# A change to a kernel

A Trainium2 kernel in raw Bass. Each change is traced through the code before it is run; then its result is given, and at the end why.

## The inputs

From the reference program:

~~~python
kernel_name = 'mk_audio_tower_d1_tok_audfeat768_r4_c40f69'
~~~

The reference program's inputs, by name, type and shape:

~~~text
x: float32 [64, 256, 192]
L0_tok_Wq: float32 [8, 16]
L0_tok_bq: float32 [8]
L0_tok_Wkv: float32 [16, 16]
L0_tok_bkv: float32 [8]
L0_attn_Wq: float32 [192, 768]
L0_attn_Wk: float32 [192, 192]
L0_attn_Wv: float32 [192, 192]
L0_attn_Wo: float32 [768, 192]
L0_ffn_in_weight: float32 [768, 192]
L0_ffn_in_bias: float32 [768]
L0_ffn_out_weight: float32 [768, 192]
~~~

## The kernel

This version passes the check below. Parts that the changes do not touch are left out, as marked.

~~~python
from contextlib import ExitStack
import numpy as np
import concourse.bass as bass
from concourse import mybir
ALU = mybir.AluOpType
ACT = mybir.ActivationFunctionType
F32 = mybir.dt.float32
F32R = mybir.dt.float32r
BF16 = mybir.dt.bfloat16
AX_X = mybir.AxisListType.X
P = 128
D = 192
D2 = D - P
DP = 2 * P
T = 16
T2 = T // 2
NH, NKV, HD = 12, 3, 64
REP = NH // NKV
DQ, DKV = NH * HD, NKV * HD
BANKW = 384
HALF = HD // 2
HID = 768
NM = HID // P
SCALE = float(np.float32((HD * 4 / 12) ** -0.5))
TOK_SCALE = float(np.float32(1.0) / np.sqrt(np.float32(D)))
EPS = 1e-5
NEG = -1e30
def const_tables():
    inv = (1.0 / np.power(np.float32(10000.0), np.arange(0, HD, 2, dtype=np.float32) / np.float32(HD))).astype(np.float32)
    fr = np.outer(np.arange(P, dtype=np.float32), inv).astype(np.float32)
    cos, sin = np.cos(fr).astype(np.float32), np.sin(fr).astype(np.float32)
    row = np.arange(P)
    blk = (row[:, None] // T2 == row[None, :] // T2)
    return {
        "ident": np.eye(P, dtype=np.float32),
        "rope_c": np.concatenate([cos, cos], 1),
        "rope_s": np.concatenate([sin, -sin], 1),
        "score_mask": np.where(blk, 0.0, NEG).astype(np.float32),
        "block_ones": (row[:, None] // T == np.arange(P // 2)[None, :] // T2).astype(np.float32),
        "head_sel": np.repeat(np.eye(NH, dtype=np.float32), P, axis=1),
    }
def program(nc, x, w_tok, b_tok, bq_row, w_att1, w_att2, wo, w_in1, w_in2, b_in, w_out,
            c_ident, c_rope_c, c_rope_s, c_mask, c_blk, c_sel, out):
    NSEQ = x.shape[0]
    NP = NSEQ // 2
    with ExitStack() as ctx:
        def sb(name, shape, dt=F32):
            return ctx.enter_context(nc.sbuf_tensor(name, shape, dt))
        def sem(name):
            return ctx.enter_context(nc.semaphore(name))
        RING = [ctx.enter_context(nc.psum_tensor(f"ring{a}", [P, 1536], F32)) for a in range(2)]
        B6 = ctx.enter_context(nc.psum_tensor("bank6", [P, 512], F32))
        B7 = ctx.enter_context(nc.psum_tensor("bank7", [P, 512], F32))
        ident, rope_c, rope_s = sb("ident", [P, P]), sb("rope_c", [P, HD]), sb("rope_s", [P, HD])
        smask, blk = sb("smask", [P, P]), sb("blk", [P, P // 2])
        sel_f, sel = sb("sel_f", [NH, NH * P]), sb("sel", [P, NH * P], BF16)
        half_neg = sb("half_neg", [P, 2])
        wrep = sb("wrep", [P, 3, T2])
        bd_qk, bd_v = sb("bd_qk", [P, P]), sb("bd_v", [P, P // 2])
        bqk_row, bias_rows = sb("bqk_row", [P, DP]), sb("bias_rows", [P, 2])
        bias_sc = sb("bias_sc", [P, 1])
        w_raw1, w_raw2 = sb("w_raw1", [P, 1152]), sb("w_raw2", [P, 1152])
        WH1, WL1, W2S = (sb(n, [P, 1152], F32R) for n in ("WH1", "WL1", "W2S"))
        wo_sb = sb("wo_sb", [P, NM, D])
        win_raw = sb("win_raw", [P, 2 * HID])
        FH1, FL1, F2S = (sb(n, [P, HID], F32R) for n in ("FH1", "FL1", "F2S"))
        b_hid, wout_sb = sb("b_hid", [P, NM]), sb("wout_sb", [P, NM, D])
        x_sb = sb("x_sb", [P, 2, 2, D])
        qkT1, qkT2 = sb("qkT1", [P, 2, DP]), sb("qkT2", [D2, 2, DP])
        t_s, t_e, t_a, t_aT = (sb(n, [P, 2, P]) for n in ("t_s", "t_e", "t_a", "t_aT"))
        t_max, t_neg, t_sum, t_rs = (sb(n, [P, 2]) for n in ("t_max", "t_neg", "t_sum", "t_rs"))
        t_v, h_next, h_cur = (sb(n, [P, 2, D]) for n in ("t_v", "h_next", "h_cur"))
        st1, mv1, ve1, rs1 = sb("st1", [P, 2, 6]), sb("mv1", [P, 2, 2]), sb("ve1", [P, 2]), sb("rs1", [P, 2])
        xn = sb("xn", [P, 2, DP])
        XH, XL = sb("XH", [P, 2, DP], F32R), sb("XL", [P, 2, DP], F32R)
        rot_c, rot_s = sb("rot_c", [P, 2, DQ + DKV]), sb("rot_s", [P, 2, DQ + DKV])
        q_tok, k_tok = sb("q_tok", [P, 2, DQ]), sb("k_tok", [P, 2, NKV, 2, HD])
        QH, QL = sb("QH", [P, 2, DQ], F32R), sb("QL", [P, 2, DQ], F32R)
        KH, KL = sb("KH", [P, 2, NKV, 2 * P], F32R), sb("KL", [P, 2, NKV, 2 * P], F32R)
        m_q, negmT = sb("m_q", [P, 2, NH]), sb("negmT", [P, 2, P], BF16)
        E = sb("E", [P, 2, NKV, 512])
        v1 = sb("v1", [P, 2, NKV, HD + 1])
        rden, O_sb, OT = sb("rden", [P, 2, 2, 6]), sb("O_sb", [P, 2, DQ]), sb("OT", [P, 2, DQ])
        h2 = sb("h2", [P, 2, D])
        st2, mv2, ve2, rs2 = sb("st2", [P, 2, 6]), sb("mv2", [P, 2, 2]), sb("ve2", [P, 2]), sb("rs2", [P, 2])
        hn = sb("hn", [P, 2, DP])
        HH, HL = sb("HH", [P, 2, 2, P], F32R), sb("HL", [P, 2, 2, P], F32R)
        G, out_sb = sb("G", [P, NM, 2 * P]), sb("out_sb", [P, 2, D])
        s_const, s_w1, s_w2, s_w3 = sem("s_const"), sem("s_w1"), sem("s_w2"), sem("s_w3")
        s_scaled, s_bd, s_split, s_zero, s_sel = (
            sem(n) for n in ("s_scaled", "s_bd", "s_split", "s_zero", "s_sel"))
        pool_passed, dve_passed = sem("pool_passed"), sem("dve_passed")
# ... lines 93 to 95 left out
        t_exp, t_rcp, t_norm = sem("t_exp"), sem("t_rcp"), sem("t_norm")
        aT_out, v_out, h_out = sem("aT_out"), sem("v_out"), sem("h_out")
        ln1_st, ln1_mv, ln1_ve, ln1_rs, xn_out = (
            sem(n) for n in ("ln1_st", "ln1_mv", "ln1_ve", "ln1_rs", "xn_out"))
        h_kept = sem("h_kept")
        xT_mm, XH_out, XL_out = sem("xT_mm"), sem("XH_out"), sem("XL_out")
        qkv_mm = sem("qkv_mm")
        rot_out = sem("rot_out")
        v1_out, q_out = sem("v1_out"), sem("q_out")
        qT_mm, QH_out, KH_out, QL_out = (sem(n) for n in ("qT_mm", "QH_out", "KH_out", "QL_out"))
        mx_mm, m_out, mT_mm, negm_out = (sem(n) for n in ("mx_mm", "m_out", "mT_mm", "negm_out"))
        st_mm, exp_out = sem("st_mm"), sem("exp_out")
        pv_mm, rden_out, O_out, oT_mm, OT_out = (sem(n) for n in ("pv_mm", "rden_out", "O_out", "oT_mm", "OT_out"))
        y_mm, h2_out = sem("y_mm"), sem("h2_out")
        ln2_st, ln2_mv, ln2_ve, ln2_rs, hn_out = (
            sem(n) for n in ("ln2_st", "ln2_mv", "ln2_ve", "ln2_rs", "hn_out"))
        hT_mm, HH_out, HL_out = sem("hT_mm"), sem("HH_out"), sem("HL_out")
        hid_mm = sem("hid_mm")
        gelu_out = sem("gelu_out")
        ffn_mm, res_out, stored = sem("ffn_mm"), sem("res_out"), sem("stored")
        x_dram = x.rearrange("s (i r) d -> s r i d", i=2)
        block = ctx.enter_context(nc.Block())
        def need(eng, s, value):
            if not isinstance(value, int) or value > 0:
                eng.wait_ge(s, value)
        def wait_apart(eng, passed, *waits):
            for s, v in waits:
                need(eng, s, v)
            eng.sem_inc(passed, 1)
        def run(eng, step):
# ... lines 126 to 128 left out
            with eng.Fori(2, NP - 1) as p:
                step(p, True, True, True)
            step(NP - 1, True, False, True)
            step(NP, False, False, True)
        @block.sync
        def _(sp):
            for dst, src in ((ident, c_ident), (blk, c_blk), (smask, c_mask), (rope_c, c_rope_c),
                             (rope_s, c_rope_s), (sel_f, c_sel)):
                sp.dma_start(dst[:], src).then_inc(s_const, 16)
            for dst, src in ((wrep[:].rearrange("p j s -> p (j s)"), w_tok), (bias_rows[:], b_tok),
                             (bqk_row[:, 0:P], bq_row)):
                sp.dma_start(dst, src).then_inc(s_w1, 16)
            def step(p, att, tok, ffn):
                if tok:
                    n = p + 1
                    need(sp, h_mm, n)
                    for a in range(2):
                        sp.dma_start(x_sb[:, :, a, :], x_dram[bass.ds(2 * n + a, 1)].rearrange("o r i d -> (o r) i d")
                                     ).then_inc(x_loaded, 16)
                if ffn:
                    n = p - 1
                    sp.wait_ge(res_out, n + 1)
                    sp.dma_start(out[bass.ds(2 * n, 2)].rearrange("a r d -> r a d"), out_sb[:]).then_inc(stored, 16)
            step(-1, False, True, False)
            step(0, True, True, False)
            step(1, True, True, True)
            with sp.Fori(2, NP - 1) as p:
                step(p, True, True, True)
            step(NP - 1, True, False, True)
            step(NP, False, False, True)
            sp.wait_ge(stored, 16 * NP)
        @block.scalar
        def _(act):
            for dst, src in ((w_raw1, w_att1), (w_raw2, w_att2)):
                act.dma_start(dst[:], src).then_inc(s_w2, 16)
            for dst, src in ((win_raw[:, 0:HID], w_in1), (win_raw[:, HID:2 * HID], w_in2), (b_hid[:], b_in),
                             (wo_sb[:], wo.rearrange("(m r) d -> r m d", r=P)),
                             (wout_sb[:], w_out.rearrange("(m r) d -> r m d", r=P))):
# ... lines 167 to 181 stand in the diff
                        act.wait_ge(hid_mm, 3 * (p - 1) + m // 2 + 1)
                        bank = (B7, B6, B7)[m // 2]
                        nc.scalar.activation(G[:, m, :], bank[:, (m % 2) * DP:(m % 2 + 1) * DP], ACT.Gelu,
                                             bias=b_hid[:, m:m + 1]).then_inc(gelu_out, 1)
# ... lines 186 to 215 stand in the diff
                    act.wait_ge(h_mm, n + 1)
# ... lines 217 to 226 stand in the diff
            nc.gpsimd.memset(half_neg[:], -0.5).then_inc(s_zero, 1)
            nc.gpsimd.memset(v1[:, :, :, HD:HD + 1], 1.0).then_inc(s_zero, 1)
            for zeroed in (KH[:], KL[:]):
# ... lines 230 to 245 stand in the diff
                            pool.wait_ge(rot_out, 6 * p + 3 * a + b + 1)
                            if b < 2:
                                c = slice(b * BANKW, (b + 1) * BANKW)
                                nc.gpsimd.tensor_tensor(q_tok[:, a, c], rot_c[:, a, c], rot_s[:, a, c],
                                                        ALU.add).then_inc(q_out, 1)
                            else:
                                c = slice(DQ, DQ + DKV)
# ... lines 253 to 282 stand in the diff
            dve.wait_ge(s_const, 16 * 6)
            dve.wait_ge(s_w1, 16 * 3)
            nc.vector.tensor_scalar(wrep[:, 0, :], wrep[:, 0, :], TOK_SCALE, None, ALU.mult).then_inc(s_scaled, 1)
            nc.vector.tensor_scalar(bias_sc[:], bias_rows[:, 0:1], TOK_SCALE, None, ALU.mult).then_inc(s_scaled, 1)
            nc.vector.tensor_scalar(bqk_row[:, 0:P], bqk_row[:, 0:P], TOK_SCALE, None, ALU.mult).then_inc(s_scaled, 1)
            nc.vector.memset(bqk_row[:, P:DP], 0.0).then_inc(s_scaled, 1)
            dve.wait_ge(s_scaled, 4)
            blk_v = blk[:].rearrange("p (b s) -> p b s", s=T2)
            for j, dst in ((0, bd_qk[:, 0:P // 2]), (1, bd_qk[:, P // 2:P]), (2, bd_v[:])):
                nc.vector.tensor_tensor(dst.rearrange("p (b s) -> p b s", s=T2), blk_v,
                                        wrep[:, j:j + 1, :].broadcast_to([P, 8, T2]), ALU.mult).then_inc(s_bd, 1)
            dve.wait_ge(s_zero, 6)
            nc.vector.tensor_copy(sel[0:NH], sel_f[:]).then_inc(s_sel, 1)
            dve.wait_ge(s_w2, 16 * 2)
            nc.vector.tensor_copy(WH1[:], w_raw1[:]).then_inc(s_split, 1)
            nc.vector.tensor_copy(W2S[:], w_raw2[:]).then_inc(s_split, 1)
            dve.wait_ge(s_split, 2)
            nc.vector.tensor_tensor(WL1[:], w_raw1[:], WH1[:].bitcast(F32), ALU.subtract).then_inc(s_split, 1)
            nc.vector.tensor_tensor(W2S[D2:P, :], w_raw2[D2:P, :], W2S[D2:P, :].bitcast(F32),
                                    ALU.subtract).then_inc(s_split, 1)
            dve.wait_ge(s_w3, 16 * 5)
            nc.vector.tensor_copy(FH1[:], win_raw[:, 0:HID]).then_inc(s_split, 1)
            nc.vector.tensor_copy(F2S[:], win_raw[:, HID:2 * HID]).then_inc(s_split, 1)
            dve.wait_ge(s_split, 6)
            nc.vector.tensor_tensor(FL1[:], win_raw[:, 0:HID], FH1[:].bitcast(F32), ALU.subtract).then_inc(s_split, 1)
            nc.vector.tensor_tensor(F2S[D2:P, :], win_raw[D2:P, HID:2 * HID], F2S[D2:P, :].bitcast(F32),
                                    ALU.subtract).then_inc(s_split, 1)
            def stats(src, st, mv, a, s_st, s_mv, done):
# ... lines 311 to 365 stand in the diff
                        dve.wait_ge(s_bd, 3)
                    nc.vector.tensor_tensor(qkT1[:], B6[:].rearrange("p (a c) -> p a c", a=2),
                                            bqk_row[:].rearrange("p (o c) -> p o c", o=1).broadcast_to([P, 2, DP]), ALU.add)
                    nc.vector.tensor_tensor(qkT2[:], B7[0:D2, :].rearrange("p (a c) -> p a c", a=2),
# ... lines 370 to 383 stand in the diff
                                            smask[:].rearrange("p (o c) -> p o c", o=1).broadcast_to([P, 2, P]),
# ... lines 385 to 414 stand in the diff
            def group(out_ap, terms):
                for i, (lhsT, rhs) in enumerate(terms):
                    last = nc.tensor.matmul(out_ap, lhsT, rhs, start=(i == 0), stop=(i == len(terms) - 1))
                return last
            pe.wait_ge(s_const, 16 * 6)
            pe.wait_ge(s_w3, 16 * 5)
            pe.wait_ge(s_split, 8)
            pe.wait_ge(s_bd, 3)
# ... lines 423 to 485 stand in the diff
                            nc.tensor.matmul(dst, x_sb[:, i, a, 0:P], bd_qk[:], start=True, stop=True)
# ... lines 487 to 502 stand in the diff
                        last = nc.tensor.matmul(B6[i * D2:(i + 1) * D2, 0:2 * D], bd_v[:],
                                                x_sb[:, i].rearrange("p a d -> p (a d)"), start=True, stop=True)
                    last.then_inc(v_mm, 1)
                    for a in range(2):
                        last = group(B7[:, a * P:(a + 1) * P], (
# ... lines 508 to 546 stand in the diff
                    for i in range(2):
                        nc.tensor.matmul(B6[i * D2:(i + 1) * D2, 0:2 * D], bd_qk[:, 0:P // 2],
                                         x_sb[:, i].rearrange("p a d -> p (a d)"), start=True, stop=False,
                                         skip_group_check=True)
                    for a in range(2):
                        last = nc.tensor.matmul(B6[:, a * D:(a + 1) * D], t_aT[:, a, :], t_v[:, a, :],
# ... lines 553 to 563 stand in the diff
                              [(OT[:, a, t * P:(t + 1) * P], wo_sb[:, t, :]) for t in range(6)]).then_inc(y_mm, 1)
            run(pe, step)
def laid_out(x, tok_Wq, tok_bq, tok_Wkv, tok_bkv, Wq, Wk, Wv, Wo, in_weight, in_bias, out_weight):
    w_att = np.concatenate([Wq, Wk, Wv], axis=1)
    w_in = in_weight.T
    return {
        "x": x,
        "w_tok": np.tile(np.concatenate([tok_Wq.T, tok_Wkv.T], axis=1), (P // T, 1)),
        "b_tok": np.tile(np.stack([tok_bq, tok_bkv], axis=1), (P // T2, 1)),
        "bq_row": np.tile(tok_bq[None, :], (P, P // T2)),
        "w_att1": w_att[0:P], "w_att2": np.concatenate([w_att[P:D], w_att[P:D]], axis=0),
        "wo": Wo,
        "w_in1": w_in[0:P], "w_in2": np.concatenate([w_in[P:D], w_in[P:D]], axis=0),
        "b_in": in_bias.reshape(NM, P).T,
        "w_out": out_weight,
    }
_INS = ["x", "L0_tok_Wq", "L0_tok_bq", "L0_tok_Wkv", "L0_tok_bkv", "L0_attn_Wq", "L0_attn_Wk", "L0_attn_Wv",
        "L0_attn_Wo", "L0_ffn_in_weight", "L0_ffn_in_bias", "L0_ffn_out_weight"]
def kernel(**inputs):
    import numpy as _np
    import concourse.bacc as _bacc
    from concourse import mybir as _mybir
    from concourse.bass_utils import run_bass_kernel_spmd as _run
# ... lines 587 to 597 left out
~~~

## The check

Each version is built for the chip and then run in the instruction-level simulator with its race detector on. The run must end, and the outputs must be finite and agree with the reference within bounds. A version can fail by a data race, a semaphore race, a deadlock, NaN or inf, wrong values, a read of memory that it has not written, or a refusal by the build. The simulator fills memory that was never written with NaN and refuses most reads of bytes that still belong to an earlier tile. The race detector takes semaphore waits and drains, with what follows from them, as order. Queue order serves between TensorE's matmuls and transposes, except in the row-tile case below; on another engine it does not order a compute instruction's write after an earlier compute instruction's read, whatever the distance. It also counts as data races, when nothing orders them, two engines on one PSUM bank and 32-partition quadrant, reads included; two matmuls from different row tiles of one tiling mode into one bank and quadrant; and two Pool instructions in which different Q7 cores both read or both write the same 16 partitions, the cores being counted from each operand's start partition. A wait on an engine's compute instruction covers its earlier compute instructions. Most reads of SBUF or PSUM bytes last written under another tensor's name are refused, padding included.

## Change 1, to the kernel above

~~~diff
--- before.py
+++ after.py
@@ -167,15 +167,9 @@
                 act.dma_start(dst, src).then_inc(s_w3, 16)
             def step(p, att, tok, ffn):
                 n = p + 1
-                if att:
-                    for a in range(2):
-                        act.wait_ge(xT_mm, 2 * p + a + 1)
-                        need(act, qkv_mm, 6 * (p - 1) + 3 * a + 3)
-                        nc.scalar.copy(XH[:, a, :], RING[a][:, 0:DP]).then_inc(XH_out, 1)
                 if ffn:
                     act.wait_ge(hT_mm, p)
                     nc.scalar.copy(HH[:].rearrange("p c a t -> p (c a t)"), B6[:]).then_inc(HH_out, 1)
-                if ffn:
                     if isinstance(p, int) and p == 1:
                         act.wait_ge(s_w3, 16 * 5)
                     for m in range(NM):
@@ -186,30 +180,33 @@
                 if att:
                     for a in range(2):
                         act.wait_ge(qT_mm, 2 * p + a + 1)
-                        need(act, st_mm, 6 * (p - 1) + 3 * a + 3)
+                        nc.scalar.copy(QH[:, a, :], RING[a][:, 0:DQ]).then_inc(QH_out, 1)
                         if isinstance(p, int) and p == 0 and a == 0:
                             act.wait_ge(s_zero, 6)
                         for k in range(2):
                             rows = slice(k * HD, (k + 1) * HD)
                             nc.scalar.copy(KH[rows, a, :, k * P:(k + 1) * P], RING[a][rows, 1024:1024 + 2 * DKV].rearrange(
                                 "p (g t) -> p g t", g=NKV)).then_inc(KH_out, 1)
-                        nc.scalar.copy(QH[:, a, :], RING[a][:, 0:DQ]).then_inc(QH_out, 1)
                 if tok:
                     act.wait_ge(v_mm, n + 1)
                     if isinstance(p, int) and p == -1:
                         act.wait_ge(s_w1, 16 * 3)
                     nc.scalar.activation(t_v[:], B6[:, 0:2 * D].rearrange("p (a d) -> p a d", a=2), ACT.Identity,
                                          bias=bias_rows[:, 1:2]).then_inc(v_out, 1)
+                def score_exp(a, g):
+                    act.wait_ge(st_mm, 6 * p + 3 * a + g + 1)
+                    nc.scalar.activation(E[:, a, g, :], RING[a][:, 512 * g:512 * (g + 1)], ACT.Exp,
+                                         scale=SCALE).then_inc(exp_out, 1)
+                if att:
+                    score_exp(0, 0)
+                if tok:
                     act.wait_ge(s_neg, n + 1)
                     for a in range(2):
                         nc.scalar.activation(t_e[:, a, :], t_s[:, a, :], ACT.Exp, bias=t_neg[:, a:a + 1],
                                              accum_out=t_sum[:, a:a + 1]).then_inc(t_exp, 1)
                 if att:
-                    for a in range(2):
-                        for g in range(NKV):
-                            act.wait_ge(st_mm, 6 * p + 3 * a + g + 1)
-                            nc.scalar.activation(E[:, a, g, :], RING[a][:, 512 * g:512 * (g + 1)], ACT.Exp,
-                                                 scale=SCALE).then_inc(exp_out, 1)
+                    for a, g in ((0, 1), (0, 2), (1, 0), (1, 1), (1, 2)):
+                        score_exp(a, g)
                 if tok:
                     act.wait_ge(aT_mm, n + 1)
                     nc.scalar.copy(t_aT[:].rearrange("p a c -> p (a c)"), B7[:, 0:DP]).then_inc(aT_out, 1)
@@ -217,10 +214,16 @@
                     need(act, h_kept, n)
                     nc.scalar.activation(h_next[:], B6[:, 0:2 * D].rearrange("p (a d) -> p a d", a=2), ACT.Identity,
                                          bias=bias_sc[:, 0:1]).then_inc(h_out, 1)
-                if att:
-                    for a in range(2):
-                        act.wait_ge(oT_mm, 2 * p + a + 1)
-                        nc.scalar.copy(OT[:, a, :], RING[a][:, 0:DQ]).then_inc(OT_out, 1)
+                def o_turned(a):
+                    act.wait_ge(oT_mm, 2 * p + a + 1)
+                    nc.scalar.copy(OT[:, a, :], RING[a][:, 0:DQ]).then_inc(OT_out, 1)
+                if att:
+                    o_turned(0)
+                if tok:
+                    act.wait_ge(xT_mm, n + 1)
+                    nc.scalar.copy(XH[:].rearrange("p a c -> p (a c)"), B7[:]).then_inc(XH_out, 1)
+                if att:
+                    o_turned(1)
             run(act, step)
         @block.gpsimd
         def _(pool):
@@ -230,16 +233,9 @@
                 nc.gpsimd.memset(zeroed.bitcast(F32), 0.0).then_inc(s_zero, 1)
             for zeroed in (negmT[:], sel[:]):
                 nc.gpsimd.memset(zeroed, 0.0).then_inc(s_zero, 1)
-            def normalise(src, mean_var, ve, rs, dst, a):
-                nc.gpsimd.tensor_scalar(dst[:, a, 0:D], src[:, a, :], mean_var[:, a, 0:1], rs[:, a:a + 1],
-                                        ALU.subtract, ALU.mult)
-                return nc.gpsimd.tensor_scalar(dst[:, a, D:DP], src[:, a, P:D], mean_var[:, a, 0:1], rs[:, a:a + 1],
-                                               ALU.subtract, ALU.mult)
             def step(p, att, tok, ffn):
                 n = p + 1
                 if att:
-                    wait_apart(pool, pool_passed, (h2_out, 2 * p))
-                    nc.gpsimd.tensor_copy(h_cur[:], h_next[:]).then_inc(h_kept, 1)
                     for a in range(2):
                         need(pool, qT_mm, 2 * (p - 1) + a + 1)
                         for b in range(3):
@@ -253,30 +249,22 @@
                                 kc, ks = (r[:, a, c].rearrange("p (g o d) -> p g o d", g=NKV, o=1)
                                           .broadcast_to([P, NKV, 2, HD]) for r in (rot_c, rot_s))
                                 nc.gpsimd.tensor_tensor(k_tok[:, a], kc, ks, ALU.add).then_inc(q_out, 1)
+                    wait_apart(pool, pool_passed, (h2_out, 2 * p))
+                    nc.gpsimd.tensor_copy(h_cur[:], h_next[:]).then_inc(h_kept, 1)
                 if tok:
                     wait_apart(pool, pool_passed, (s_max, n + 1))
                     nc.gpsimd.tensor_scalar(t_neg[:], t_max[:], -1.0, None, ALU.mult).then_inc(s_neg, 1)
-                    wait_apart(pool, pool_passed, (t_rcp, n + 1))
-                    for a in range(2):
-                        nc.gpsimd.tensor_scalar(t_a[:, a, :], t_e[:, a, :], t_rs[:, a:a + 1], None,
-                                                ALU.mult).then_inc(t_norm, 1)
                     wait_apart(pool, pool_passed, (ln1_mv, 2 * n + 2))
                     nc.gpsimd.tensor_scalar(ve1[:], mv1[:, :, 1], EPS, None, ALU.add).then_inc(ln1_ve, 1)
                     pool.wait_ge(ln1_ve, n + 1)
                     nc.gpsimd.tensor_tensor(rs1[:], ve1[:], half_neg[:], ALU.pow).then_inc(ln1_rs, 1)
-                    wait_apart(pool, pool_passed, (ln1_rs, n + 1), (xT_mm, 2 * n))
-                    for a in range(2):
-                        normalise(h_next, mv1, ve1, rs1, xn, a).then_inc(xn_out, 1)
-                if att:
-                    need(pool, hT_mm, p)
+                if att:
                     for a in range(2):
                         wait_apart(pool, pool_passed, (ln2_mv, 2 * p + a + 1))
                         nc.gpsimd.tensor_scalar(ve2[:, a:a + 1], mv2[:, a, 1:2], EPS, None, ALU.add).then_inc(ln2_ve, 1)
                         pool.wait_ge(ln2_ve, 2 * p + a + 1)
                         nc.gpsimd.tensor_tensor(rs2[:, a:a + 1], ve2[:, a:a + 1], half_neg[:, 0:1],
                                                 ALU.pow).then_inc(ln2_rs, 1)
-                        wait_apart(pool, pool_passed, (ln2_rs, 2 * p + a + 1))
-                        normalise(h2, mv2, ve2, rs2, hn, a).then_inc(hn_out, 1)
             run(pool, step)
         @block.vector
         def _(dve):
@@ -311,55 +299,78 @@
                 nc.vector.bn_stats(st[:, a, :], src[:, a, :]).then_inc(s_st, 1)
                 wait_apart(dve, dve_passed, (s_st, done))
                 nc.vector.bn_aggr(mv[:, a, :], st[:, a, :]).then_inc(s_mv, 1)
+            def normalise(src, mean_var, rs, dst, a):
+                nc.vector.tensor_scalar(dst[:, a, 0:D], src[:, a, :], mean_var[:, a, 0:1], rs[:, a:a + 1],
+                                        ALU.subtract, ALU.mult)
+                return nc.vector.tensor_scalar(dst[:, a, D:DP], src[:, a, P:D], mean_var[:, a, 0:1], rs[:, a:a + 1],
+                                               ALU.subtract, ALU.mult)
             def step(p, att, tok, ffn):
                 n = p + 1
-                if att:
-                    for a in range(2):
-                        dve.wait_ge(XH_out, 2 * p + a + 1)
-                        nc.vector.tensor_tensor(XL[:, a, :], RING[a][:, 0:DP], XH[:, a, :].bitcast(F32),
-                                                ALU.subtract).then_inc(XL_out, 1)
+                def rotate(a):
+                    need(dve, q_out, 6 * (p - 1) + 3 * a + 3)
+                    for b in range(3):
+                        heads = 6 if b < 2 else NKV
+                        src = RING[a][:, 512 * b:512 * b + heads * HD]
+                        c = slice(b * BANKW, b * BANKW + heads * HD)
+                        dve.wait_ge(qkv_mm, 6 * p + 3 * a + b + 1)
+                        cos = rope_c[:].rearrange("p (o d) -> p o d", o=1).broadcast_to([P, heads, HD])
+                        sin = rope_s[:].rearrange("p (o t d) -> p o t d", o=1, t=2).broadcast_to([P, heads, 2, HALF])
+                        nc.vector.tensor_tensor(rot_c[:, a, c].rearrange("p (h d) -> p h d", d=HD),
+                                                src.rearrange("p (h d) -> p h d", d=HD), cos, ALU.mult)
+                        nc.vector.tensor_tensor(rot_s[:, a, c].rearrange("p (h t d) -> p h t d", t=2, d=HALF),
+                                                src.rearrange("p (h t d) -> p h t d", t=2, d=HALF)[:, :, ::-1, :],
+                                                sin, ALU.mult).then_inc(rot_out, 1)
+                    need(dve, pv_mm, 2 * (p - 1) + a + 1)
+                    if isinstance(p, int) and p == 0 and a == 0:
+                        dve.wait_ge(s_zero, 6)
+                    nc.vector.tensor_copy(v1[:, a, :, 0:HD], RING[a][:, 1024 + DKV:1024 + 2 * DKV].rearrange(
+                        "p (g d) -> p g d", g=NKV)).then_inc(v1_out, 1)
+                def key_max(a):
+                    dve.wait_ge(mx_mm, 2 * p + a + 1)
+                    nc.vector.reduce_max(m_q[:, a, :], RING[a][:].rearrange("p (h k) -> p h k", k=P),
+                                         AX_X).then_inc(m_out, 1)
+                def minus_max(a):
+                    dve.wait_ge(mT_mm, 2 * p + a + 1)
+                    nc.vector.tensor_scalar(negmT[0:NH, a, :], RING[a][0:NH, 0:P], -1.0, None,
+                                            ALU.mult).then_inc(negm_out, 1)
+                def o_normalised(a):
+                    o_ps = RING[a][:, 0:1024].rearrange("p (b c) -> p b c", b=2)[:, :, 0:6 * (HD + 1)].rearrange(
+                        "p b (h e) -> p b h e", e=HD + 1)
+                    dve.wait_ge(pv_mm, 2 * p + a + 1)
+                    nc.vector.reciprocal(rden[:, a], o_ps[:, :, :, HD]).then_inc(rden_out, 1)
+                    dve.wait_ge(rden_out, 2 * p + a + 1)
+                    nc.vector.tensor_tensor(O_sb[:, a, :].rearrange("p (b h d) -> p b h d", b=2, h=6),
+                                            o_ps[:, :, :, 0:HD],
+                                            rden[:, a].rearrange("p b (h o) -> p b h o", o=1).broadcast_to([P, 2, 6, HD]),
+                                            ALU.mult).then_inc(O_out, 1)
+                if att:
+                    rotate(0)
                 if ffn:
                     dve.wait_ge(HH_out, p)
                     nc.vector.tensor_tensor(HL[:].rearrange("p c a t -> p (c a t)"), B6[:],
                                             HH[:].rearrange("p c a t -> p (c a t)").bitcast(F32),
                                             ALU.subtract).then_inc(HL_out, 1)
                 if att:
-                    for a in range(2):
-                        need(dve, q_out, 6 * (p - 1) + 3 * a + 3)
-                        for b in range(3):
-                            heads = 6 if b < 2 else NKV
-                            src = RING[a][:, 512 * b:512 * b + heads * HD]
-                            c = slice(b * BANKW, b * BANKW + heads * HD)
-                            dve.wait_ge(qkv_mm, 6 * p + 3 * a + b + 1)
-                            cos = rope_c[:].rearrange("p (o d) -> p o d", o=1).broadcast_to([P, heads, HD])
-                            sin = rope_s[:].rearrange("p (o t d) -> p o t d", o=1, t=2).broadcast_to([P, heads, 2, HALF])
-                            nc.vector.tensor_tensor(rot_c[:, a, c].rearrange("p (h d) -> p h d", d=HD),
-                                                    src.rearrange("p (h d) -> p h d", d=HD), cos, ALU.mult)
-                            nc.vector.tensor_tensor(rot_s[:, a, c].rearrange("p (h t d) -> p h t d", t=2, d=HALF),
-                                                    src.rearrange("p (h t d) -> p h t d", t=2, d=HALF)[:, :, ::-1, :],
-                                                    sin, ALU.mult).then_inc(rot_out, 1)
-                        need(dve, pv_mm, 2 * (p - 1) + a + 1)
-                        if isinstance(p, int) and p == 0 and a == 0:
-                            dve.wait_ge(s_zero, 6)
-                        nc.vector.tensor_copy(v1[:, a, :, 0:HD], RING[a][:, 1024 + DKV:1024 + 2 * DKV].rearrange(
-                            "p (g d) -> p g d", g=NKV)).then_inc(v1_out, 1)
-                    for a in range(2):
+                    rotate(1)
+                    for a in range(2):
+                        dve.wait_ge(QH_out, 2 * p + a + 1)
+                        nc.vector.tensor_tensor(QL[:, a, :], RING[a][:, 0:DQ], QH[:, a, :].bitcast(F32),
+                                                ALU.subtract)
                         dve.wait_ge(KH_out, 4 * p + 2 * a + 2)
-                        if isinstance(p, int) and p == 0 and a == 0:
-                            dve.wait_ge(s_zero, 6)
                         for k in range(2):
                             rows = slice(k * HD, (k + 1) * HD)
-                            nc.vector.tensor_tensor(KL[rows, a, :, k * P:(k + 1) * P],
-                                                    RING[a][rows, 1024:1024 + 2 * DKV].rearrange("p (g t) -> p g t", g=NKV),
-                                                    KH[rows, a, :, k * P:(k + 1) * P].bitcast(F32), ALU.subtract)
-                        dve.wait_ge(QH_out, 2 * p + a + 1)
-                        nc.vector.tensor_tensor(QL[:, a, :], RING[a][:, 0:DQ], QH[:, a, :].bitcast(F32),
-                                                ALU.subtract).then_inc(QL_out, 1)
+                            last = nc.vector.tensor_tensor(
+                                KL[rows, a, :, k * P:(k + 1) * P],
+                                RING[a][rows, 1024:1024 + 2 * DKV].rearrange("p (g t) -> p g t", g=NKV),
+                                KH[rows, a, :, k * P:(k + 1) * P].bitcast(F32), ALU.subtract)
+                        last.then_inc(QL_out, 1)
                 if ffn:
                     dve.wait_ge(ffn_mm, 2 * p)
                     need(dve, stored, 16 * (p - 1))
                     nc.vector.tensor_tensor(out_sb[:], B6[:, 0:2 * D].rearrange("p (a d) -> p a d", a=2), h2[:],
                                             ALU.add).then_inc(res_out, 1)
+                if att:
+                    key_max(0)
                 if tok:
                     dve.wait_ge(qkT_mm, n + 1)
                     if isinstance(p, int) and p == -1:
@@ -370,14 +381,8 @@
                                             bqk_row[0:D2, :].rearrange("p (o c) -> p o c", o=1).broadcast_to([D2, 2, DP]),
                                             ALU.add).then_inc(qkT_out, 1)
                 if att:
-                    for a in range(2):
-                        dve.wait_ge(mx_mm, 2 * p + a + 1)
-                        nc.vector.reduce_max(m_q[:, a, :], RING[a][:].rearrange("p (h k) -> p h k", k=P),
-                                             AX_X).then_inc(m_out, 1)
-                    for a in range(2):
-                        dve.wait_ge(mT_mm, 2 * p + a + 1)
-                        nc.vector.tensor_scalar(negmT[0:NH, a, :], RING[a][0:NH, 0:P], -1.0, None,
-                                                ALU.mult).then_inc(negm_out, 1)
+                    minus_max(0)
+                    key_max(1)
                 if tok:
                     dve.wait_ge(s_mm, n + 1)
                     nc.vector.tensor_tensor(t_s[:], B7[:, 0:DP].rearrange("p (a c) -> p a c", a=2),
@@ -385,30 +390,43 @@
                                             ALU.add).then_inc(s_masked, 1)
                     dve.wait_ge(s_masked, n + 1)
                     nc.vector.reduce_max(t_max[:], t_s[:], AX_X).then_inc(s_max, 1)
+                if att:
+                    minus_max(1)
+                if tok:
                     dve.wait_ge(t_exp, 2 * n + 2)
                     nc.vector.reciprocal(t_rs[:], t_sum[:]).then_inc(t_rcp, 1)
-                if att:
-                    for a in range(2):
-                        o_ps = RING[a][:, 0:1024].rearrange("p (b c) -> p b c", b=2)[:, :, 0:6 * (HD + 1)].rearrange(
-                            "p b (h e) -> p b h e", e=HD + 1)
-                        dve.wait_ge(pv_mm, 2 * p + a + 1)
-                        nc.vector.reciprocal(rden[:, a], o_ps[:, :, :, HD]).then_inc(rden_out, 1)
-                        dve.wait_ge(rden_out, 2 * p + a + 1)
-                        nc.vector.tensor_tensor(O_sb[:, a, :].rearrange("p (b h d) -> p b h d", b=2, h=6),
-                                                o_ps[:, :, :, 0:HD],
-                                                rden[:, a].rearrange("p b (h o) -> p b h o", o=1).broadcast_to([P, 2, 6, HD]),
-                                                ALU.mult).then_inc(O_out, 1)
+                    dve.wait_ge(t_rcp, n + 1)
+                    for a in range(2):
+                        nc.vector.tensor_scalar(t_a[:, a, :], t_e[:, a, :], t_rs[:, a:a + 1], None,
+                                                ALU.mult).then_inc(t_norm, 1)
+                if att:
+                    o_normalised(0)
                 if tok:
                     dve.wait_ge(h_out, n + 1)
                     for a in range(2):
                         stats(h_next, st1, mv1, a, ln1_st, ln1_mv, 2 * n + a + 1)
-                if att:
+                    dve.wait_ge(ln1_rs, n + 1)
+                    need(dve, xT_mm, n)
+                    for a in range(2):
+                        normalise(h_next, mv1, rs1, xn, a).then_inc(xn_out, 1)
+                if att:
+                    o_normalised(1)
+                if tok:
+                    dve.wait_ge(XH_out, n + 1)
+                    nc.vector.tensor_tensor(XL[:].rearrange("p a c -> p (a c)"), B7[:],
+                                            XH[:].rearrange("p a c -> p (a c)").bitcast(F32),
+                                            ALU.subtract).then_inc(XL_out, 1)
+                if att:
+                    dve.wait_ge(h_kept, p + 1)
                     for a in range(2):
                         dve.wait_ge(y_mm, 2 * p + a + 1)
                         nc.vector.tensor_tensor(h2[:, a, :], RING[a][:, 1024:1024 + D], h_cur[:, a, :],
                                                 ALU.add).then_inc(h2_out, 1)
                         dve.wait_ge(h2_out, 2 * p + a + 1)
                         stats(h2, st2, mv2, a, ln2_st, ln2_mv, 2 * p + a + 1)
+                        dve.wait_ge(ln2_rs, 2 * p + a + 1)
+                        need(dve, hT_mm, p)
+                        normalise(h2, mv2, rs2, hn, a).then_inc(hn_out, 1)
             run(dve, step)
         @block.tensor
         def _(pe):
@@ -423,63 +441,111 @@
             pe.wait_ge(s_sel, 1)
             def step(p, att, tok, ffn):
                 n = p + 1
-                if att:
-                    for a in range(2):
-                        pe.wait_ge(xn_out, 2 * p + a + 1)
-                        need(pe, h2_out, 2 * (p - 1) + a + 1)
-                        nc.tensor.transpose(RING[a][:, 0:P], xn[:, a, 0:P], ident[:])
-                        nc.tensor.transpose(RING[a][:, P:DP], xn[:, a, P:DP], ident[:]).then_inc(xT_mm, 1)
+                toks_done = NP if isinstance(p, int) and p == NP else p + 1
+                def qkv(a):
+                    need(pe, h2_out, 2 * (p - 1) + a + 1)
+                    x1h, x2h, x1l, x2l = XH[:, a, 0:P], XH[:, a, P:DP], XL[:, a, 0:P], XL[:, a, P:DP]
+                    for b in range(3):
+                        c = slice(b * BANKW, (b + 1) * BANKW)
+                        group(RING[a][:, 512 * b:512 * b + BANKW],
+                              ((x1h, WH1[:, c]), (x1h, WL1[:, c]), (x1l, WH1[:, c]),
+                               (x2h, W2S[:, c]), (x2l, W2S[:, c]))).then_inc(qkv_mm, 1)
+                def qk_turned(a):
+                    pe.wait_ge(q_out, 6 * p + 3 * a + 3)
+                    pe.wait_ge(v1_out, 2 * p + a + 1)
+                    for t in range(6):
+                        nc.tensor.transpose(RING[a][:, t * P:(t + 1) * P], q_tok[:, a, t * P:(t + 1) * P], ident[:])
+                    for g in range(NKV):
+                        last = nc.tensor.transpose(RING[a][:, 1024 + g * P:1024 + (g + 1) * P],
+                                                   k_tok[:, a, g].rearrange("p o d -> p (o d)"), ident[:])
+                    last.then_inc(qT_mm, 1)
+                def ffn_second(a):
+                    pe.wait_ge(gelu_out, 6 * p)
+                    group(B6[:, a * D:(a + 1) * D],
+                          [(G[:, m, a * P:(a + 1) * P], wout_sb[:, m, :]) for m in range(NM)]).then_inc(ffn_mm, 1)
+                def scores_for_max(a):
+                    pe.wait_ge(QL_out, 2 * p + a + 1)
+                    for t in range(6):
+                        last = nc.tensor.matmul(RING[a][:, t * DP:(t + 1) * DP], QH[:, a, t * P:(t + 1) * P],
+                                                KH[:, a, t // 2, :], start=True, stop=True)
+                    last.then_inc(mx_mm, 1)
+                def max_turned(a):
+                    pe.wait_ge(m_out, 2 * p + a + 1)
+                    nc.tensor.transpose(RING[a][0:NH, 0:P], m_q[:, a, :], ident[:]).then_inc(mT_mm, 1)
+                def scores(a):
+                    pe.wait_ge(negm_out, 2 * p + a + 1)
+                    for g in range(NKV):
+                        for odd in range(2):
+                            base = 512 * g + odd * DP
+                            kh, kl = (k[:, a, g, odd * P:(odd + 1) * P] for k in (KH, KL))
+                            qh, ql = (q[:, a, g * DP:(g + 1) * DP] for q in (QH, QL))
+                            for i, (lhsT, rhs) in enumerate(((kh, qh), (kl, qh), (kh, ql))):
+                                nc.tensor.matmul(RING[a][:, base:base + DP], lhsT, rhs, start=(i == 0), stop=(i == 2))
+                            for t in range(2):
+                                h = REP * g + 2 * t + odd
+                                last = nc.tensor.matmul(RING[a][:, base + t * P:base + (t + 1) * P],
+                                                        sel[:, h * P:(h + 1) * P], negmT[:, a, :],
+                                                        start=False, stop=True, skip_group_check=True)
+                        last.then_inc(st_mm, 1)
+                def probs_v(a):
+                    for h in range(NH):
+                        g, pos = h // REP, (h % 2) * 2 + (h % REP) // 2
+                        if h % REP == 0:
+                            pe.wait_ge(exp_out, 6 * p + 3 * a + g + 1)
+                        col = 512 * (h // 6) + (h % 6) * (HD + 1)
+                        last = nc.tensor.matmul(RING[a][:, col:col + HD + 1], E[:, a, g, pos * P:(pos + 1) * P],
+                                                v1[:, a, g, :], start=True, stop=True)
+                    last.then_inc(pv_mm, 1)
+                def o_turned(a):
+                    pe.wait_ge(O_out, 2 * p + a + 1)
+                    for t in range(6):
+                        last = nc.tensor.transpose(RING[a][:, t * P:(t + 1) * P], O_sb[:, a, t * P:(t + 1) * P], ident[:])
+                    last.then_inc(oT_mm, 1)
+                if att:
+                    pe.wait_ge(XH_out, p + 1)
+                    pe.wait_ge(XL_out, p + 1)
+                    qkv(0)
                 if ffn:
                     pe.wait_ge(hn_out, 2 * p)
-                    need(pe, h_out, NP if isinstance(p, int) and p >= NP - 1 else p + 1)
+                    pe.wait_ge(h_out, toks_done)
                     for c in range(2):
                         for a in range(2):
                             last = nc.tensor.transpose(B6[:, (2 * c + a) * P:(2 * c + a + 1) * P],
                                                        hn[:, a, c * P:(c + 1) * P], ident[:])
                     last.then_inc(hT_mm, 1)
                 if att:
-                    for a in range(2):
-                        pe.wait_ge(XH_out, 2 * p + a + 1)
-                        pe.wait_ge(XL_out, 2 * p + a + 1)
-                        x1h, x2h, x1l, x2l = XH[:, a, 0:P], XH[:, a, P:DP], XL[:, a, 0:P], XL[:, a, P:DP]
-                        for b in range(3):
-                            c = slice(b * BANKW, (b + 1) * BANKW)
-                            group(RING[a][:, 512 * b:512 * b + BANKW],
-                                  ((x1h, WH1[:, c]), (x1h, WL1[:, c]), (x1l, WH1[:, c]),
-                                   (x2h, W2S[:, c]), (x2l, W2S[:, c]))).then_inc(qkv_mm, 1)
+                    qkv(1)
                 if ffn:
                     pe.wait_ge(HH_out, p)
                     pe.wait_ge(HL_out, p)
                     for j, bank in enumerate((B7, B6, B7)):
                         if j == 0:
-                            need(pe, aT_out, NP if isinstance(p, int) and p >= NP - 1 else p + 1)
+                            pe.wait_ge(XL_out, toks_done)
                         if j == 2:
                             pe.wait_ge(gelu_out, 6 * (p - 1) + 2)
                         for m in (2 * j, 2 * j + 1):
                             c = slice(m * P, (m + 1) * P)
                             h1h, h2h = (HH[:, k].rearrange("p a t -> p (a t)") for k in range(2))
-                            h1l, h2l = HL[:, 0].rearrange("p a t -> p (a t)"), HL[:, 1].rearrange("p a t -> p (a t)")
+                            h1l, h2l = (HL[:, k].rearrange("p a t -> p (a t)") for k in range(2))
                             last = group(bank[:, (m % 2) * DP:(m % 2 + 1) * DP],
                                          ((FH1[:, c], h1h), (FH1[:, c], h1l), (FL1[:, c], h1h),
                                           (F2S[:, c], h2h), (F2S[:, c], h2l)))
                         last.then_inc(hid_mm, 1)
-                for a in range(2):
-                    if att:
-                        pe.wait_ge(q_out, 6 * p + 3 * a + 3)
-                        pe.wait_ge(v1_out, 2 * p + a + 1)
-                        for t in range(6):
-                            nc.tensor.transpose(RING[a][:, t * P:(t + 1) * P], q_tok[:, a, t * P:(t + 1) * P], ident[:])
-                        for g in range(NKV):
-                            last = nc.tensor.transpose(RING[a][:, 1024 + g * P:1024 + (g + 1) * P],
-                                                       k_tok[:, a, g].rearrange("p o d -> p (o d)"), ident[:])
-                        last.then_inc(qT_mm, 1)
-                    if ffn:
-                        pe.wait_ge(gelu_out, 6 * p)
-                        group(B6[:, a * D:(a + 1) * D],
-                              [(G[:, m, a * P:(a + 1) * P], wout_sb[:, m, :]) for m in range(NM)]).then_inc(ffn_mm, 1)
+                if att:
+                    qk_turned(0)
+                if ffn:
+                    ffn_second(0)
+                if att:
+                    qk_turned(1)
+                if ffn:
+                    ffn_second(1)
+                if att:
+                    scores_for_max(0)
                 if tok:
                     pe.wait_ge(x_loaded, 32 * (n + 1))
                     need(pe, res_out, n - 1)
+                    if isinstance(p, int) and p >= 0:
+                        need(pe, XL_out, n)
                     for a in range(2):
                         for i in range(2):
                             dst = B6[:, a * DP:(a + 1) * DP].rearrange("p (k i c) -> p k i c", k=2, i=2)[:, :, i, :]
@@ -487,16 +553,11 @@
                     for i in range(2):
                         for a in range(2):
                             dst = B7[0:D2, a * DP:(a + 1) * DP].rearrange("p (k i c) -> p k i c", k=2, i=2)[:, :, i, :]
-                            last = nc.tensor.matmul(dst, x_sb[:, i, a, P:D],
-                                                    bd_qk[:], start=True, stop=True)
+                            last = nc.tensor.matmul(dst, x_sb[:, i, a, P:D], bd_qk[:], start=True, stop=True)
                     last.then_inc(qkT_mm, 1)
                 if att:
-                    for a in range(2):
-                        pe.wait_ge(QL_out, 2 * p + a + 1)
-                        for t in range(6):
-                            last = nc.tensor.matmul(RING[a][:, t * DP:(t + 1) * DP], QH[:, a, t * P:(t + 1) * P],
-                                                    KH[:, a, t // 2, :], start=True, stop=True)
-                        last.then_inc(mx_mm, 1)
+                    scores_for_max(1)
+                    max_turned(0)
                 if tok:
                     pe.wait_ge(qkT_out, n + 1)
                     for i in range(2):
@@ -508,39 +569,16 @@
                             (qkT1[:, a, 0:P], qkT1[:, a, P:DP]), (qkT2[:, a, 0:P], qkT2[:, a, P:DP])))
                     last.then_inc(s_mm, 1)
                 if att:
-                    for a in range(2):
-                        pe.wait_ge(m_out, 2 * p + a + 1)
-                        nc.tensor.transpose(RING[a][0:NH, 0:P], m_q[:, a, :], ident[:]).then_inc(mT_mm, 1)
-                    for a in range(2):
-                        pe.wait_ge(negm_out, 2 * p + a + 1)
-                        for g in range(NKV):
-                            for odd in range(2):
-                                base = 512 * g + odd * DP
-                                kh, kl = (k[:, a, g, odd * P:(odd + 1) * P] for k in (KH, KL))
-                                qh, ql = (q[:, a, g * DP:(g + 1) * DP] for q in (QH, QL))
-                                for i, (lhsT, rhs) in enumerate(((kh, qh), (kl, qh), (kh, ql))):
-                                    nc.tensor.matmul(RING[a][:, base:base + DP], lhsT, rhs, start=(i == 0), stop=(i == 2))
-                                for t in range(2):
-                                    h = REP * g + 2 * t + odd
-                                    last = nc.tensor.matmul(RING[a][:, base + t * P:base + (t + 1) * P],
-                                                            sel[:, h * P:(h + 1) * P], negmT[:, a, :],
-                                                            start=False, stop=True, skip_group_check=True)
-                            last.then_inc(st_mm, 1)
+                    scores(0)
+                    max_turned(1)
+                    scores(1)
                 if tok:
                     for a in range(2):
                         pe.wait_ge(t_norm, 2 * n + a + 1)
                         last = nc.tensor.transpose(B7[:, a * P:(a + 1) * P], t_a[:, a, :], ident[:])
                     last.then_inc(aT_mm, 1)
                 if att:
-                    for a in range(2):
-                        for h in range(NH):
-                            g, pos = h // REP, (h % 2) * 2 + (h % REP) // 2
-                            if h % REP == 0:
-                                pe.wait_ge(exp_out, 6 * p + 3 * a + g + 1)
-                            col = 512 * (h // 6) + (h % 6) * (HD + 1)
-                            last = nc.tensor.matmul(RING[a][:, col:col + HD + 1], E[:, a, g, pos * P:(pos + 1) * P],
-                                                    v1[:, a, g, :], start=True, stop=True)
-                        last.then_inc(pv_mm, 1)
+                    probs_v(0)
                 if tok:
                     pe.wait_ge(v_out, n + 1)
                     pe.wait_ge(aT_out, n + 1)
@@ -553,11 +591,16 @@
                                                 start=False, stop=True, skip_group_check=True)
                     last.then_inc(h_mm, 1)
                 if att:
-                    for a in range(2):
-                        pe.wait_ge(O_out, 2 * p + a + 1)
-                        for t in range(6):
-                            last = nc.tensor.transpose(RING[a][:, t * P:(t + 1) * P], O_sb[:, a, t * P:(t + 1) * P], ident[:])
-                        last.then_inc(oT_mm, 1)
+                    probs_v(1)
+                    o_turned(0)
+                if tok:
+                    for a in range(2):
+                        pe.wait_ge(xn_out, 2 * n + a + 1)
+                        nc.tensor.transpose(B7[:, a * DP:a * DP + P], xn[:, a, 0:P], ident[:])
+                        last = nc.tensor.transpose(B7[:, a * DP + P:(a + 1) * DP], xn[:, a, P:DP], ident[:])
+                    last.then_inc(xT_mm, 1)
+                if att:
+                    o_turned(1)
                     for a in range(2):
                         pe.wait_ge(OT_out, 2 * p + a + 1)
                         group(RING[a][:, 1024:1024 + D],
~~~

### Trace

1. The diff, in order.
   - ACT: the XH copy moves to the tok part, reading all of B7, one XH_out per step. QH goes before KH and the `st_mm` and `qkv_mm` waits go. Score exps and OT copies are interleaved with tok work.
   - Pool: `normalise` and the t_a scaling leave, and h_cur moves behind the q/k adds.
   - DVE: gains `normalise` and t_a. XL reads B7, QL goes before KL, and `h_kept` is waited on.
   - PE: xn transposes go to B7 with one xT_mm per tok step. `toks_done` replaces the NP expressions, and attention halves alternate with tok and ffn parts.

2. Counts. XH_out, XL_out and xT_mm now rise once per tok step, p=-1..NP-2.
   - At p=-1, n=0, ACT waits xT_mm 1, DVE waits XH_out 1, and both reach 1. At p=0 `qkv` waits `XH_out, p + 1` = 1, which is already met.
   - At a middle p, step p-1 has raised them to p+1.
   - At p=NP-1 the wait is NP, the final total. At p=NP `toks_done` is NP, not NP+1.
   - t_norm, xn_out and hn_out keep two per step, each now wholly from DVE, so no semaphore gets two producers.

3. Does B7 get overwritten while in use?
   - PE writes xT after `pe.wait_ge(aT_out, n + 1)`, so ACT's t_aT read is finished.
   - XH follows xT_mm and XL follows XH_out, so ACT and DVE never share the bank.
   - The next writer with ffn is hid j=0, behind `pe.wait_ge(XL_out, toks_done)`. At p=0 there is no ffn, but `need(pe, XL_out, n)` waits for 1. Inside Fori that line is skipped, yet ffn already waited for p+1 = n.
   - Gelu's reads of B7 precede the tok write through `gelu_out, 6 * p` in `ffn_second`.
   Four 128-column fp32 outputs fill exactly 512 columns, one bank.

4. XH and XL lost `qkv_mm`. Can ACT overwrite XH(p) while qkv(p) reads it? ACT waits xT_mm n+1, and PE issues that transpose after both qkv halves. The Trainium skill says matmuls complete in program order, so the reads are over. XL inherits this through XH_out. ACT's overwrite against DVE's older XL read is ordered because qkv waited XL_out.

5. QH and KH lost the `st_mm` wait. ACT waits qT_mm for p, which PE issues after the scores of p-1. DVE's QL read of p-1 was awaited by PE through QL_out. DVE reads RING banks 0-1 for QL while ACT may still copy KH from columns 1024:1408, bank 2: different banks. KL then waits both KH copies. QL has no increment, but QL_out sits on the later KL, and a wait on it covers QL. The removed KL `s_zero` wait is preceded by one in `rotate(0)` at p=0.

6. B6. hT writes after `h_out` toks_done. At p=NP the last B6 reader is DVE's out_sb add of NP-1; hn_out 2·NP comes later on DVE and covers it. The tok write needs res_out p, incremented in the same step; at p=0 XL_out 1 covers h_out, since XH follows h_out on ACT.

7. RING. Without xT there, the first writer is qkv(a), behind h2_out 2(p-1)+a+1 (bank 2). PE itself waited OT_out for banks 0-1. `qk_turned` waits q_out and v1_out, so DVE is done. `max_turned(a)` touches bank 0 after m_out, and scores follow negm_out. `probs_v` writes bank 0 after exp g=0, and reaches bank 1 at h=6, after the g=1 wait. This holds for either interleaving.

8. Moved DVE reads.
   - t_a waits t_rcp for its own t_rs, and t_exp 2n+2 for t_e. ACT's next t_e write waits s_neg, hence s_max, a later DVE instruction. Writing t_a follows s_mm, behind the old aT on PE.
   - `normalise` for xn waits ln1_rs; Pool had waited ln1_mv, so mv1 is complete too. `need(dve, xT_mm, n)` guards xn, and hT_mm p guards hn.
   - Pool rewrites rs1 and rs2 only after a later ln1_mv or ln2_mv from DVE.
   - The pointer scalars are fp32 `[P, 1]`, which the Trainium skill allows on this engine.

9. h_next and h_cur. Does Pool read h_next before ACT wrote it? It has waited rot_out of p, which follows qkv, XL_out, XH_out and so h_out. h_cur overwrites after h2_out 2p. DVE adds after `dve.wait_ge(h_kept, p + 1)`. ACT's rewrite of h_next needs h_kept n and h_mm; PE had waited XL_out p+1, which lies behind DVE's normalise of the previous h_next. The h2 write against DVE's own out_sb read, in step NP-1 without tok, is ordered by the own-queue wait `rden_out`.

10. Deadlock at a middle p.
   - PE: qkv0, hT, qkv1, hid, turn0, ffn0, turn1, ffn1, max0, tok qk, max1, turn of max0, s, scores0, turn of max1, scores1, aT, pv0, h, pv1, oT0, xT, oT1, y.
   - DVE: QL of both halves precede res_out, whose ffn_mm comes before max0. key_max(0) precedes qkT, and minus_max(0) needs only the turn of max0. key_max(1) precedes t_s, and minus_max(1) follows s_max.
   - ACT: exp(0,0) needs scores0 only, then s_neg comes from Pool. Its five other exps need scores1, whose negm is done before DVE waits t_exp.
   - The tail: h_out, ln1_mv, Pool's ln1_rs, then xn_out releases xT. o_normalised(0) is before it and o_normalised(1) after, matching oT0, xT, oT1. ACT runs OT0, XH, OT1 in the same order.
   - Pool: q adds need rot_out only, and ln1 comes before ln2 as on DVE.
   No cycle appears.

11. Values. xn's duplicated columns land in B7 at a·256+128, the layout XH and XL flatten from, so W2S still meets the same rows. B7 is fully written before the 512-column read, leaving no unwritten byte.

12. Weighing: no fault survives. The riskiest access is the xT write and XH/XL read in the shared B7, closed by `pe.wait_ge(aT_out, n + 1)` before it and `pe.wait_ge(XL_out, toks_done)` after it, with the int-only wait at p=0. The omitted lines could hide something, but the printed ones point to a pass.

Verdict before the run: it passes the check (chance of passing: 88 in 100).

### Result

The version passed the check.

## Why change 1 passed

A near version failed with a data race:

~~~text
RaceCondition: Single-core race (core 0)
READ(h_cur) without proper synchronization with prior op WRITE(h_cur) which is Pool instruction #455, but this READ is only synchronized with Pool instructions through #454.
Prior Instruction I-539 :  PL TensorCopy out=[dt.float32@h_cur_set:[[384, 128], [1, 384]]] in=[dt.float32@h_next_set:[[384, 128], [1, 384]]]  update:S[h_kept]++1
Current Instruction I-1027 : DVE TensorTensor wait:S[y_mm]>=63 out=[dt.float32@h2_set:[[384, 128], [1, 192]]] in=[dt.float32@ring0_set+1024:[[1536, 128], [1, 192]], dt.float32@h_cur_set:[[384, 128], [1, 192]]] op=AluOpType.add  update:S[h2_out]++1
~~~

From that version to this one:

~~~diff
--- before.py
+++ after.py
@@ -418,4 +418,5 @@
                                             ALU.subtract).then_inc(XL_out, 1)
                 if att:
+                    dve.wait_ge(h_kept, p + 1)
                     for a in range(2):
                         dve.wait_ge(y_mm, 2 * p + a + 1)
~~~

The easiest break is the moved `nc.gpsimd.tensor_copy(h_cur[:], h_next[:])`. It now stands after the q/k adds, so their `q_out`, which PE waits on before the work that ends in `y_mm`, no longer covers it. Before the move the copy came first and `q_out` did cover it.

In a step with token work, later Pool instructions bring the order back: DVE waits `ln1_rs`, raised after the copy. The step with `att` but no `tok`, `step(NP - 1, True, False, True)`, has neither that wait nor `s_neg`. There `dve.wait_ge(h_kept, p + 1)` is the line that orders the copy before the `h2` add.

The near version lacks only that line. Its message names the pair: Pool I-539 writing `h_cur` as #455, and DVE I-1027 reading it with `S[y_mm]>=63`. Since 2·31 + 0 + 1 = 63, this is p = 31, a = 0, likely the last attention step. DVE was synchronized through #454, likely the last `k_tok` add.

The deciding rule is the stated check, applied by the message: waits order two engines, and a wait on an engine's compute instruction covers its earlier compute instructions, not its later ones.

On a chip. No chip run of this version is shown, and a pass in the simulator leaves that open.

The trace in hindsight. The forecast was right. Step 9 decided it by quoting `dve.wait_ge(h_kept, p + 1)`, but it did not say that `q_out` had stopped covering the copy, or that only the step without `tok` depends on the line. Step 12 named B7 as the riskiest access; the near version's run points to `h_cur`.

Step 10 is false in "Its five other exps need scores1": (0, 1) and (0, 2) need `scores(0)`, and only the three with a = 1 need `scores(1)`. It is also false in "q adds need rot_out only": `need(pool, qT_mm, 2 * (p - 1) + a + 1)` makes them wait for the previous step's transposes too. The order stays free of a cycle.

The pass settles for the checker the B7 sharing and the interleaving. The calls for p = -1, 0 and 1 stand in left-out lines of `run`; the trace's use of them agrees with the same calls printed in the `sync` block.

To carry over. When a copy moves behind another engine's signal source on the same queue, check that each reader's waits still cover it, above all in the edge step where the other work that ordered it is switched off.
